# A change to a kernel

A Trainium2 kernel in raw Bass. Each change is traced through the code before it is run; then its result is given, and at the end why.

## The inputs

The reference program's inputs, by name, type and shape:

~~~text
x: float32 [64, 32, 512]
cond_128: float32 [64, 128]
fside_S_0: float32 [32]
L0_cond_W0: float32 [128, 128]
L0_cond_b0: float32 [128]
L0_cond_W1: float32 [128, 128]
L0_cond_b1: float32 [128]
L0_cond_W2: float32 [128, 8]
L0_cond_b2: float32 [8]
L0_cond_weight: float32 [8, 32, 32, 1]
L0_cond_bias_k: float32 [8, 32]
L0_attn_in_proj_w: float32 [10304, 512]
L0_attn_conv_weight: float32 [6144, 4]
L0_attn_conv_bias: float32 [6144]
L0_attn_dt_bias: float32 [64]
L0_attn_A_log: float32 [64]
L0_attn_D: float32 [64]
L0_attn_norm_weight: float32 [4096]
L0_attn_out_proj_w: float32 [512, 4096]
L0_cond2_weight: float32 [32, 8, 9]
L0_cond2_c_weight: float32 [32, 128]
L0_ffn_weight: float32 [512, 512]
L0_ffn_bias: float32 [512]
L0_ffn_centroids: float32 [64, 512]
L0_ffn_assignments: int32 [512]
~~~

## The kernel

This version passes the check below. Parts that the changes do not touch are left out, as marked.

~~~python
from contextlib import ExitStack
import concourse.bass as bass
from concourse import mybir
from concourse.alu_op_type import AluOpType as ALU
F32 = mybir.dt.float32
FR = mybir.dt.float32r
I32 = mybir.dt.int32
ACT = mybir.ActivationFunctionType
AX = mybir.AxisListType
NT = 16
NS = 32
XP = 520
RW = 3
RO = 2
C_ID, C_U, C_GM, C_WM, C_ONE, C_R, C_V, C_B4, C_T16, C_IOTA, C_END = 0, 128, 256, 384, 512, 640, 768, 800, 804, 820, 821
P_CW, P_CB, P_D, P_NW, P_B0, P_B1, P_DTB, P_AL, P_FS, P_END = 0, 192, 240, 272, 304, 305, 306, 307, 308, 309
ATANH = (0.3333333366025886, 0.19999853166420317, 0.14296178984803795, 0.10853288028800023, 0.11612164156967222)
GELU_IN = 128 + 128 + 64 + 8
class Queue:
    def __init__(self, book, step=1):
        self.items, self.book = [], book
    def wait(self, kind, key):
        self.items.append(("wait", kind, key))
    def op(self, fn, kind=None, key=None, step=1):
        if kind is not None:
            events = self.book.setdefault(kind, {})
            assert key not in events, (kind, key)
            events[key] = (len(events) + 1) * step
        self.items.append(("op", fn, kind, step))
    def emit(self, eng, sems):
        seen = {}
        for it in self.items:
            if it[0] == "wait":
                v = self.book[it[1]][it[2]]
                if seen.get(it[1], 0) < v:
                    eng.wait_ge(sems[it[1]], v)
                    seen[it[1]] = v
            else:
                ins = it[1](eng)
                if it[2] is not None:
                    ins.then_inc(sems[it[2]], it[3])
def adaln_attn_ffn_kernel(nc, x, emb, gin, b2, wbank, biask, w_in, w_dt, w_out, prm, cst, cw4, ctxw,
                          w_ffn, b_ffn, asg, x2s, out):
    ctx = ExitStack()
    with ctx:
        def sb(name, shape, dt=F32):
            return ctx.enter_context(nc.sbuf_tensor(name, shape, dt))
        acc = sb("acc", [128, NT, XP])
        xh = sb("xh", [128, 4, 1024], FR)
        xl = sb("xl", [128, 4, 1024], FR)
        wh = sb("wh", [128, 10, 512], FR)
        wl = sb("wl", [128, 10, 512], FR)
        oh = sb("oh", [128, 4, 512], FR)
        ol = sb("ol", [128, 4, 512], FR)
        yh = sb("yh", [128, 2, 512], FR)
        yl = sb("yl", [128, 2, 512], FR)
        uf = sb("uf", [128, 128], FR)
        avh = yh[:, :, :].rearrange("p b t -> p (b t)")
        avl = yl[:, :, :].rearrange("p b t -> p (b t)")
        ah = sb("ah", [128, 8, 64], FR)
        al = sb("al", [128, 8, 64], FR)
        wdh = sb("wdh", [128, 512], FR)
        wdl = sb("wdl", [128, 512], FR)
        dtt = sb("dtt", [128, 8, 64])
        rw = sb("rw", [128, RW, 512])
        ro = sb("ro", [128, RO, 512])
        pb = sb("pb", [128, 2, 512])
        cb = sb("cb", [128, 2, 512])
        big = sb("big", [128, 9216])
        xs = big[:, 0:2048].rearrange("p (j t) -> p j t", j=4)
        gate = big[:, 2048:4096].rearrange("p (j t) -> p j t", j=4)
        xsd = big[:, 4096:6144].rearrange("p (j t) -> p j t", j=4)
        Mb = big[:, 6144:8192].rearrange("p (b h q t) -> p b h q t", b=2, h=8, q=4)
        Bs = big[:, 8192:8704]
        Cs = big[:, 8704:9216]
        dtx = sb("dtx", [128, 2, 512])
        Lt = sb("Lt", [128, 1024])
        gmt = sb("gmt", [128, 2, 128])
        y = sb("y", [128, 2, 512])
        yq = sb("yq", [128, 512])
        yg = sb("yg", [128, 512])
        ysum = sb("ysum", [128, 256])
        yss = sb("yss", [128, 2, 128])
        vr = sb("vr", [128, 4])
        rs = sb("rs", [128, 4])
        mh = sb("mh", [128, 2])
        C = sb("C", [128, C_END])
        P = sb("P", [128, P_END])
        AW = sb("AW", [128, NT, 32])
        agb = sb("agb", [64, 32])
        bd2 = sb("bd", [128, 2, 128])
        ab2 = sb("ab", [64, 2, 128])
        sm = sb("sm", [64, 64])
        scol = sb("scol", [128, 2])
        gin_t = y[:, 0, 0:GELU_IN]
        w4 = sb("w4", [128, 3, 32])
        cxb = sb("cxb", [128, NT])
        s4 = sb("s4", [128, 8])
        pmx = sb("pmx", [128, 64])
        ex = sb("ex", [128, 2, 64])
        PS = ctx.enter_context(nc.psum_tensor("PS", [128, 8, 512], F32))
        PP, PT, PG, PY, PO = (0, 1), 2, 3, (4, 5), (6, 7)
        book = {}
        pe, act, dve, pool, sp = (Queue(book) for _ in range(5))
        ident = C[:, C_ID:C_ID + 128]
        f = lambda a: a.bitcast(F32)
        def bc(a, *shape):
            return a.to_broadcast(list(shape))
        sp.op(lambda e: e.dma_start(gin_t, gin), "ld_g", 0, 16)
        sp.op(lambda e: e.dma_start(C[:, :], cst), "ld_c", 0, 16)
        sp.op(lambda e: e.dma_start(P[:, :], prm), "ld_p", 0, 16)
        wb = pb[:, 0, 0:256].rearrange("p (o k) -> p o k", o=32)
        b2t, bkt = sm[:, 0:8], pb[0:8, 1, 0:32]
        sp.op(lambda e: e.dma_start(b2t, b2), "ld_b2", 0, 16)
        sp.op(lambda e: e.dma_start(pb[:, 0, 0:256], wbank), "ld_wb", 0, 16)
        sp.op(lambda e: e.dma_start(bkt, biask), "ld_bk", 0, 16)
        sp.op(lambda e: e.dma_start(cb[:, 0, :], w_dt), "ld_wd", 0, 16)
        sp.op(lambda e: e.dma_start(y[:, 1, 0:96], cw4), "ld_c4", 0, 16)
        sp.op(lambda e: e.dma_start(yq[:, 0:128], ctxw), "ld_cx", 0, 16)
        for c in range(4):
            sp.op(lambda e, c=c: e.dma_start(acc[:, 4 * c:4 * c + 4, 4:516], x[4 * c:4 * c + 4].rearrange("t p d -> p t d")),
                  f"ld_x{c}", 0, 16)
        def load_w(u, m):
            q = 10 * u + m
            if q >= RW:
                qq = q - RW
                sp.wait("w_lo", (qq // 10, qq % 10))
                sp.wait("w_hi", (qq // 10, qq % 10))
            sp.op(lambda e: e.dma_start(rw[:, q % RW, :], w_in[(10 * (u % 8) + m)]), f"ld_w{q % RW}", (u, m), 16)
        def load_o(u, j):
            q = 4 * u + j
            if q >= RO:
                qq = q - RO
                sp.wait("o_lo", (qq // 4, qq % 4))
                sp.wait("o_hi", (qq // 4, qq % 4))
            sp.op(lambda e: e.dma_start(ro[:, q % RO, :], w_out[4 * (u % 8) + j]), f"ld_o{q % RO}", (u, j), 16)
        def split_w_hi(u, m):
            q = 10 * u + m
            act.wait(f"ld_w{q % RW}", (u, m))
            if u >= 1:
                act.wait("proj", (2 * u - 1, m))
            act.op(lambda e: e.copy(wh[:, m, :], rw[:, q % RW, :]), "w_hi", (u, m))
        def split_w_lo(u, m):
            q = 10 * u + m
            pool.wait("w_hi", (u, m))
            pool.op(lambda e: e.tensor_tensor(wl[:, m, :], rw[:, q % RW, :], f(wh[:, m, :]), ALU.subtract), "w_lo", (u, m))
        def split_o_hi(u, j):
            q, c = 4 * u + j, P_NW + 4 * (u % 8) + j
            act.wait(f"ld_o{q % RO}", (u, j))
            if u >= 1:
                act.wait("O", (2 * u - 1, 3))
            act.op(lambda e: e.mul(oh[:, j, :], ro[:, q % RO, :], P[:, c:c + 1]), "o_hi", (u, j))
        def split_o_lo(u, j):
            q, c = 4 * u + j, P_NW + 4 * (u % 8) + j
            dve.wait("o_hi", (u, j))
            dve.op(lambda e: e.scalar_tensor_tensor(out=ol[:, j, :], in0=ro[:, q % RO, :], scalar=P[:, c:c + 1],
                                                    in1=f(oh[:, j, :]), op0=ALU.mult, op1=ALU.subtract), "o_lo", (u, j))
        dve.op(lambda e: e.memset(acc[:, :, 0:4], 0.0), "pad", 0)
        dve.op(lambda e: e.memset(acc[:, :, 516:520], 0.0), "pad", 1)
        dve.op(lambda e: e.memset(scol[:, 0:1], 1.0), "sc", 0)
        dve.op(lambda e: e.memset(scol[:, 1:2], -3.0e38), "sc", 1)
        dve.wait("sc", 1)
        dve.op(lambda e: e.memset(scol[64:128, 1:2], -120.0), "sc", 2)
        dve.op(lambda e: e.memset(mh[:, :], -0.5), "sc", 3)
        dve.wait("ld_c", 0)
        dve.op(lambda e: e.tensor_copy(uf[:, :], C[:, C_U:C_U + 128]), "uf", 0)
        W0, W1, eT, W2 = gin_t[:, 0:128], gin_t[:, 128:256], gin_t[:, 256:320], gin_t[:, 320:328]
        h1, h2 = yg[:, 0:64], yg[:, 64:128]
        pe.wait("ld_g", 0)
        pe.op(lambda e: e.matmul(PS[:, PT, 0:64], W0, eT, start=True, stop=True), "mlp", 0)
        act.wait("mlp", 0)
        act.wait("ld_p", 0)
        act.op(lambda e: e.activation(h1, PS[:, PT, 0:64], ACT.Gelu, bias=P[:, P_B0:P_B0 + 1]), "mlpa", 0)
        pe.wait("mlpa", 0)
        pe.op(lambda e: e.matmul(PS[:, PG, 0:64], W1, h1, start=True, stop=True), "mlp", 1)
        act.wait("mlp", 1)
        act.op(lambda e: e.activation(h2, PS[:, PG, 0:64], ACT.Gelu, bias=P[:, P_B1:P_B1 + 1]), "mlpa", 1)
        pe.wait("mlpa", 1)
        pe.op(lambda e: e.matmul(PS[0:64, PT, 0:8], h2, W2, start=True, stop=True), "mlp", 2)
        dve.wait("mlp", 2)
        dve.wait("ld_b2", 0)
        lg, eb, att, nm1, sm1, rc1 = sm[:, 8:16], sm[:, 16:24], sm[:, 24:32], sm[:, 32:33], sm[:, 33:34], sm[:, 34:35]
        dve.op(lambda e: e.tensor_tensor(lg, PS[0:64, PT, 0:8], b2t, ALU.add), "sx", 0)
        dve.wait("sx", 0)
        dve.op(lambda e: e.tensor_reduce(nm1, lg, AX.X, ALU.max, negate=True), "sx", 1)
# ... lines 186 to 199 left out
        pe.op(lambda e: e.transpose(PS[0:8, PY[1], 0:64], att, C[0:64, C_ID:C_ID + 64]), "mix", 1)
        attr = big[:, 4096:4224].rearrange("p (t k) -> p t k", t=16)
        attT = pb[0:8, 1, 64:128]
        dve.wait("mix", 0)
        dve.op(lambda e: e.tensor_copy(big[:, 4096:4224], PS[:, PY[0], 0:128]), "mx", 0)
        dve.wait("mix", 1)
        dve.op(lambda e: e.tensor_copy(attT, PS[0:8, PY[1], 0:64]), "mx", 1)
# ... lines 207 to 209 left out
        dve.op(lambda e: e.tensor_copy(agb[:, :], PS[0:64, PG, 64:96]), "mx", 2)
        dve.wait("ld_wb", 0)
        dve.wait("mx", 0)
        def mixing_weights(c):
            tmp = big[:, 1024 * c:1024 * c + 1024].rearrange("p (t o k) -> p t o k", t=4, o=32)
            dve.op(lambda e, c=c, tmp=tmp: e.tensor_tensor(
                tmp, bc(attr[:, 4 * c:4 * c + 4, :].rearrange("p t (o k) -> p t o k", o=1), 128, 4, 32, 8),
                bc(wb.rearrange("p (u o) k -> p u o k", u=1), 128, 4, 32, 8), ALU.mult), "mxa", c)
            dve.wait("mxa", c)
            dve.op(lambda e, c=c, tmp=tmp: e.tensor_reduce(AW[:, 4 * c:4 * c + 4, :], tmp, AX.X, ALU.add), "aw", c)
        mixing_weights(0)
        dve.wait("ld_c4", 0)
        dve.op(lambda e: e.tensor_tensor(w4[:, :, :].rearrange("p q o -> p (q o)"), y[:, 1, 0:96], C[:, C_WM:C_WM + 96],
# ... lines 223 to 246 left out
        def X_bank(T):
            return (PT, PO[0], PO[1], PY[1])[T] if T < 4 else PT
        def X_dve(T):
            bd, ab = bd2[:, T % 2, :], ab2[:, T % 2, :]
            if T >= 2:
                dve.wait("X", T - 2)
            dve.wait("aw", T // 4)
            dve.op(lambda e: e.tensor_tensor(
                bd.rearrange("p (b o) -> p b o", b=4), bc(AW[:, T:T + 1, :], 128, 4, 32),
                bc(C[:, C_B4:C_B4 + 4].rearrange("p (b o) -> p b o", o=1), 128, 4, 32), ALU.mult), "bd", T)
            dve.wait("mx", 2)
            dve.op(lambda e: e.tensor_tensor(
                ab.rearrange("p (b o) -> p b o", b=4), bc(agb[:, :].rearrange("p (u o) -> p u o", u=1), 64, 4, 32),
                bc(C[0:64, C_ID + 4 * T:C_ID + 4 * T + 4].rearrange("p (b o) -> p b o", o=1), 64, 4, 32), ALU.mult), "ab", T)
        def X_pe(T, free):
            bd, ab, bank = bd2[:, T % 2, :], ab2[:, T % 2, :], X_bank(T)
            pe.wait("bd", T)
            pe.wait("ab", T)
            pe.wait(f"ld_x{T // 4}", 0)
            for w in free:
                pe.wait(*w)
            for k in range(4):
                pe.op(lambda e, k=k: e.matmul(PS[:, bank, 128 * k:128 * k + 128], acc[:, T, 4 + 128 * k:132 + 128 * k],
                                              bd, start=True, stop=False))
                fn = lambda e, k=k: e.matmul(PS[:, bank, 128 * k:128 * k + 128], C[0:64, C_ONE:C_ONE + 128], ab,
                                             start=False, stop=True)
                pe.op(fn, "X", T) if k == 3 else pe.op(fn)
        def X_split(T, dst_h=None):
            a = 128 * (T % 8)
            src = PS[:, X_bank(T), :].rearrange("p (k t) -> p k t", k=4)
            act.wait("X", T)
            act.op(lambda e: e.copy(xh[:, :, a:a + 128], src), "xh", T)
            dve.wait("xh", T)
            dve.op(lambda e: e.tensor_tensor(xl[:, :, a:a + 128], src, f(xh[:, :, a:a + 128]), ALU.subtract), "xl", T)
        def D_pe(b):
            a = 512 * (b % 2)
            pe.wait("wd", 0)
            pe.wait("wdl", 0)
            pe.wait("xl", 4 * b + 3)
            n = 0
            for k in range(4):
                for w, v in ((wdh, xh), (wdh, xl), (wdl, xh)):
                    fn = lambda e, k=k, w=w, v=v, n=n: e.matmul(PS[:, PT, :], w[:, 128 * k:128 * k + 128], v[:, k, a:a + 512],
                                                                start=(n == 0), stop=(n == 11))
                    pe.op(fn, "D", b) if n == 11 else pe.op(fn)
                    n += 1
        v0, v1, v2, v3 = y[:, 0, :], y[:, 1, :], yq[:, :], yg[:, :]
        def D_chain(b, n=None):
            count = [0]
            def step(fn):
                if count[0]:
                    dve.wait("dch", (b, count[0] - 1))
                dve.op(fn, "dch", (b, count[0]))
                count[0] += 1
            def first():
                act.wait("D", b)
                if b == 0:
                    act.wait("cx", 0)
                    act.wait("cxm", 2)
                    act.wait("w4", 0)
                else:
                    act.wait("DT", b - 1)
                    if n >= 1:
                        act.wait("yl", (n - 1, 3))
                        act.wait("ys1", (n - 1, 3))
                act.op(lambda e: e.activation(v0, PS[:, PT, :], ACT.Identity, bias=P[:, P_DTB:P_DTB + 1]), "dv", b)
                dve.wait("dv", b)
                step(lambda e: e.scalar_tensor_tensor(out=v1, in0=v0, scalar=-1.0, in1=v0, op0=ALU.mult, op1=ALU.min))
                act.wait("dch", (b, 0))
                act.op(lambda e: e.activation(v2, v1, ACT.Exp), "de", b)
                act.op(lambda e: e.activation(v0, v0, ACT.Relu), "dre", b)
                dve.wait("de", b)
            def last():
                dve.wait("al", 1)
                dve.wait("dch", (b, count[0] - 1))
                dve.op(lambda e: e.tensor_scalar(v1, v3, scol[:, 0:1], scol[:, 1:2], ALU.mult, ALU.max), "dsp", b)
            def plus_max():
                dve.wait("dre", b)
                step(lambda e: e.scalar_tensor_tensor(out=v3, in0=v3, scalar=2.0, in1=v0, op0=ALU.mult, op1=ALU.add))
            fns = [lambda e: e.tensor_scalar(v1, v2, 2.0, None, ALU.add),
                   lambda e: e.reciprocal(v3, v1),
                   lambda e: e.tensor_tensor(v1, v2, v3, ALU.mult),
                   lambda e: e.tensor_tensor(v2, v1, v1, ALU.mult),
                   lambda e: e.tensor_scalar(v3, v2, ATANH[4], None, ALU.mult)]
            fns += [lambda e, c=c: e.scalar_tensor_tensor(out=v3, in0=v3, scalar=c, in1=v2, op0=ALU.add, op1=ALU.mult)
                    for c in ATANH[3::-1]]
            fns.append(lambda e: e.scalar_tensor_tensor(out=v3, in0=v3, scalar=1.0, in1=v1, op0=ALU.add, op1=ALU.mult))
            return [first] + [lambda fn=fn: step(fn) for fn in fns] + [plus_max, last]
        def DT_pe(b, free):
            pe.wait("dsp", b)
            pe.wait("dv", b)
            for w in free:
                pe.wait(*w)
            for i in range(4):
                fn = lambda e, i=i: e.transpose(PS[:, PO[0], 128 * i:128 * i + 128], v1[:, 128 * i:128 * i + 128], ident)
                pe.op(fn, "DT", b) if i == 3 else pe.op(fn)
        def DT_split(b):
            a = 4 * (b % 2)
            src = PS[:, PO[0], :].rearrange("p (i c) -> p i c", i=4)
            act.wait("DT", b)
            act.op(lambda e: e.copy(dtt[:, a:a + 4, :], src[:, :, 0:64]), "dtt", b)
            act.op(lambda e: e.copy(ah[:, a:a + 4, :], src[:, :, 64:128]), "ah", b)
            dve.wait("ah", b)
            dve.op(lambda e: e.tensor_tensor(al[:, a:a + 4, :], src[:, :, 64:128], f(ah[:, a:a + 4, :]), ALU.subtract), "alo", b)
        shared = [("mx", 2)]
        def who(n):
            return n // 16, (n % 16) // 2, n % 2
        def proj(n, m):
            half, g, tb = who(n)
            u, q, a = n // 2, 10 * n + m, 512 * (n % 2)
            pe.wait("w_hi", (u, m))
            pe.wait("w_lo", (u, m))
            pe.wait("xl", 4 * (2 * half + tb) + 3)
            if q >= 2:
                pe.wait("ev", divmod(q - 2, 10))
            bank = PP[q % 2]
            i = 0
            for k in range(4):
                for w, v in ((wh, xh), (wh, xl), (wl, xh)):
                    fn = lambda e, k=k, w=w, v=v, i=i: e.matmul(PS[:, bank, :], w[:, m, 128 * k:128 * k + 128],
                                                                v[:, k, a:a + 512], start=(i == 0), stop=(i == 11))
                    pe.op(fn, "proj", (n, m)) if i == 11 else pe.op(fn)
                    i += 1
        def evac(n, m):
            half, g, tb = who(n)
            q = 10 * n + m
            bank = PP[q % 2]
            act.wait("proj", (n, m))
            if m < 6:
                z = 6 * n + m
                if z >= 2:
                    act.wait("tap", (*divmod(z - 2, 6), 2))
                    act.wait("silu", divmod(z - 2, 6))
                c = 6 * g + m
                if z == 0:
                    act.wait("mx", 1)
                    act.wait("aw", 3)
                    act.wait("wd", 0)
                    act.wait("mix", 2)
                if z == 1 or z == 0:
                    act.wait("wdl", 0)
                act.op(lambda e: e.copy(pb[:, z % 2, :], PS[:, bank, :]), "pc", (n, m))
                act.op(lambda e: e.activation(cb[:, z % 2, :], PS[:, bank, :], ACT.Identity, bias=P[:, P_CB + c:P_CB + c + 1],
                                              scale=P[:, P_CW + 4 * c + 3:P_CW + 4 * c + 4]), "ev", (n, m))
            else:
                if n >= 1:
                    act.wait("yg", (n - 1, 3))
                act.op(lambda e: e.activation(gate[:, m - 6, :], PS[:, bank, :], ACT.Silu), "ev", (n, m))
        def taps(n, m):
            half, g, tb = who(n)
            z, c = 6 * n + m, 6 * g + m
            cv = cb[:, z % 2, :].rearrange("p (s t) -> p s t", t=32)
            pv = pb[:, z % 2, :].rearrange("p (s t) -> p s t", t=32)
            dve.wait("ev", (n, m))
            for i, d in enumerate((1, 2, 3)):
                w = P[:, P_CW + 4 * c + 3 - d:P_CW + 4 * c + 4 - d]
                dve.op(lambda e, d=d, w=w: e.scalar_tensor_tensor(out=cv[:, :, d:32], in0=pv[:, :, 0:32 - d], scalar=w,
                                                                  in1=cv[:, :, d:32], op0=ALU.mult, op1=ALU.add),
                       "tap", (n, m, i))
                if i < 2:
                    dve.wait("tap", (n, m, i))
        def silu(n, m):
            z = 6 * n + m
            act.wait("tap", (n, m, 2))
            if m < 2:
                if n >= 1:
                    act.wait("G", (n - 1, 3))
                dst = (Bs, Cs)[m]
            else:
                if n >= 1:
                    act.wait("T", (n - 1, 3))
                    act.wait("xsd", (n - 1, 3))
                dst = xs[:, m - 2, :]
            act.op(lambda e: e.activation(dst, cb[:, z % 2, :], ACT.Silu), "silu", (n, m))
        def xsd_op(n, j):
            half, g, tb = who(n)
            act.wait("silu", (n, 2 + j))
            if n >= 1:
                act.wait("y", (n - 1, 3))
            c = P_D + 4 * g + j
            act.op(lambda e: e.mul(xsd[:, j, :], xs[:, j, :], P[:, c:c + 1]), "xsd", (n, j))
        def av(n):
            half, g, tb = who(n)
            b = 2 * half + tb
            pool.wait("dtt", b)
            pool.wait("ah", b)
            pool.wait("alo", b)
            if n >= 1:
                pool.wait("O", (n - 1, 3))
            for src, dst, kind in ((ah, avh, "avh"), (al, avl, "avl")):
                pool.op(lambda e, src=src, dst=dst: e.tensor_tensor(
                    dst.rearrange("p (i h t) -> p i h t", i=4, h=8),
                    bc(f(src[:, 4 * tb:4 * tb + 4, 8 * g:8 * g + 8]).rearrange("p i (h o) -> p i h o", o=1), 128, 4, 8, 32),
                    bc(C[:, C_V:C_V + 32].rearrange("p (a b t) -> p a b t", a=1, b=1), 128, 4, 8, 32), ALU.mult), kind, n)
        def seg(n):
            pe.wait("avh", n)
            pe.wait("avl", n)
            pe.wait("uf", 0)
            if n == 0:
                pe.wait("alo", 0)
            for r in range(2):
                if n >= 1:
                    pe.wait("acc", (n - 1, 2 + r))
                pe.op(lambda e, r=r: e.matmul(PS[:, PO[r], :], uf[:, :], avh[:, 512 * r:512 * r + 512], start=True, stop=False))
                pe.op(lambda e, r=r: e.matmul(PS[:, PO[r], :], uf[:, :], avl[:, 512 * r:512 * r + 512], start=False, stop=True),
                      "seg", (n, r))
        def expo(n):
            for r in range(2):
                act.wait("seg", (n, r))
                if n >= 1:
                    act.wait("M", (n - 1, 3))
                act.op(lambda e, r=r: e.activation(Lt[:, 512 * r:512 * r + 512], PS[:, PO[r], :], ACT.Exp), "L", (n, r))
        def A(n, i):
            z, a = 4 * n + i, 128 * i
            if i == 0 and n in block_at:
                pe.wait("dv", block_at[n])
            for m in range(6):
                pe.wait("silu", (n, m))
            if z >= 1:
                pe.wait("dtx", divmod(z - 1, 4))
            if z == 0:
                pe.wait("alo", 0)
            for j in range(4):
                fn = lambda e, j=j: e.transpose(PS[:, PT, 128 * j:128 * j + 128], xs[:, j, a:a + 128], ident)
                pe.op(fn, "T", (n, i)) if j == 3 else pe.op(fn)
            pe.wait(*shared[0])
            shared[0] = ("Gm", (n, i))
            pe.op(lambda e: e.matmul(PS[:, PG, 128 * (i % 2):128 * (i % 2) + 128], Bs[:, a:a + 128], Cs[:, a:a + 128],
                                     start=True, stop=True), "G", (n, i))
        def A_dve(n, i):
            half, g, tb = who(n)
            z, r = 4 * n + i, i % 2
            dve.wait("T", (n, i))
            dve.wait("dtt", 2 * half + tb)
            if z >= 2:
                dve.wait("Y", divmod(z - 2, 4))
            dve.op(lambda e: e.tensor_tensor(
                dtx[:, r, :].rearrange("p (h c) -> p h c", h=8), PS[:, PT, :].rearrange("p (h c) -> p h c", h=8),
                bc(dtt[:, 4 * tb + i, 8 * g:8 * g + 8].rearrange("p (h o) -> p h o", o=1), 128, 8, 64), ALU.mult), "dtx", (n, i))
            dve.wait("G", (n, i))
            if z >= 2:
                dve.wait("M", divmod(z - 2, 4))
            dve.op(lambda e: e.tensor_tensor(gmt[:, r, :], PS[:, PG, 128 * r:128 * r + 128], C[:, C_GM:C_GM + 128], ALU.mult),
                   "Gm", (n, i))
        def M_dve(n, i):
            r = i % 2
            if i >= 2 or n >= 1:
                dve.wait("Y", divmod(4 * n + i - 2, 4))
            dve.wait("L", (n, i // 2))
            dve.wait("Gm", (n, i))
            dve.op(lambda e: e.tensor_tensor(
                Mb[:, r], bc(Lt[:, 256 * i:256 * i + 256].rearrange("p (h o t) -> p h o t", h=8, o=1), 128, 8, 4, 32),
                bc(gmt[:, r, :].rearrange("p (o q t) -> p o q t", o=1, q=4), 128, 8, 4, 32), ALU.mult), "M", (n, i))
        def Y(n, i):
            z, r = 4 * n + i, i % 2
            pe.wait("M", (n, i))
            pe.wait("dtx", (n, i))
            if z >= 2:
                pe.wait("y", divmod(z - 2, 4))
            for h in range(8):
                c = 64 * (h % 2)
                fn = lambda e, h=h, c=c: e.matmul(PS[c:c + 64, PY[r], 128 * (h // 2):128 * (h // 2) + 128],
                                                  dtx[:, r, 64 * h:64 * h + 64], Mb[:, r, h], start=True, stop=True)
                pe.op(fn, "Y", (n, i)) if h == 7 else pe.op(fn)
        def y_dve(n, i):
            z, r, a = 4 * n + i, i % 2, 128 * i
            dve.wait("Y", (n, i))
            for j in range(4):
                dve.wait("xsd", (n, j))
            if n in block_at and i == 0:
                dve.wait("DT", block_at[n])
            if z == 0:
                dve.wait("DT", 0)
            if z >= 2:
                dve.wait("yq", divmod(z - 2, 4))
                dve.wait("yg", divmod(z - 2, 4))
            dve.op(lambda e: e.tensor_tensor(y[:, r, :].rearrange("p (j t) -> p j t", j=4),
                                             PS[:, PY[r], :].rearrange("p (j t) -> p j t", j=4),
# ... lines 525 to 528 left out
            if z >= 1:
                dve.wait("yl", divmod(z - 1, 4))
            dve.op(lambda e: e.tensor_tensor(yg[:, :].rearrange("p (j t) -> p j t", j=4),
                                             y[:, r, :].rearrange("p (j t) -> p j t", j=4),
                                             gate[:, :, a:a + 128], ALU.mult), "yg", (n, i))
        def y_act(n, i):
            z, r = 4 * n + i, i % 2
            act.wait("y", (n, i))
            if n in block_at and i == 0:
                act.wait("dsp", block_at[n])
            if z >= 1:
                act.wait("ys1", divmod(z - 1, 4))
            act.op(lambda e: e.activation(yq[:, :], y[:, r, :], ACT.Square), "yq", (n, i))
            act.wait("yg", (n, i))
            act.wait("seg", (n, 1))
            if z >= 2:
                act.wait("O", divmod(z - 2, 4))
            act.op(lambda e: e.copy(yh[:, r, :], yg[:, :]), "yh", (n, i))
        def y_pool(n, i):
            z, r = 4 * n + i, i % 2
            pool.wait("yq", (n, i))
            if z >= 1:
                pool.wait("ys2", divmod(z - 1, 4))
            pool.op(lambda e: e.tensor_tensor(ysum[:, :], yq[:, 0:256], yq[:, 256:512], ALU.add), "ys1", (n, i))
            pool.wait("ys1", (n, i))
            if z >= 2:
                pool.wait("S", divmod(z - 2, 4))
            pool.op(lambda e: e.tensor_tensor(yss[:, r, :], ysum[:, 0:128], ysum[:, 128:256], ALU.add), "ys2", (n, i))
            pool.wait("yh", (n, i))
            pool.op(lambda e: e.tensor_tensor(yl[:, r, :], yg[:, :], f(yh[:, r, :]), ALU.subtract), "yl", (n, i))
        def S(n, i):
            z, r = 4 * n + i, i % 2
            pe.wait("ys2", (n, i))
            pe.wait(*shared[0])
            shared[0] = ("var", (n, i))
            pe.op(lambda e: e.matmul(PS[:, PG, 256 + 128 * r:384 + 128 * r], yss[:, r, :], C[:, C_ONE:C_ONE + 128],
                                     start=True, stop=True), "S", (n, i))
        def rstd_dve(n, i):
            z, r = 4 * n + i, i % 2
            dve.wait("S", (n, i))
            if z >= 4:
                dve.wait("rs", divmod(z - 4, 4))
            dve.op(lambda e: e.tensor_scalar(vr[:, i:i + 1], PS[:, PG, 256 + 128 * r:257 + 128 * r], 1.0 / 512.0, 1e-5,
                                             ALU.mult, ALU.add), "var", (n, i))
        def rstd_pool(n, i):
            z = 4 * n + i
            pool.wait("var", (n, i))
            pool.wait("sc", 3)
            if z >= 4:
                pool.wait("acc", divmod(z - 4, 4))
            pool.op(lambda e: e.tensor_tensor(rs[:, i:i + 1], vr[:, i:i + 1], mh[:, 0:1], ALU.pow), "rs", (n, i))
        def O(n, i):
            z, r, u = 4 * n + i, i % 2, n // 2
            pe.wait("yh", (n, i))
            pe.wait("yl", (n, i))
            pe.wait("o_lo", (u, 3))
            if i < 2:
                pe.wait("L", (n, i))
            if i == 0 and n in block_at:
                pe.wait("ah", block_at[n])
                pe.wait("alo", block_at[n])
            if z >= 2:
                pe.wait("acc", divmod(z - 2, 4))
            q = 0
            for j in range(4):
                for v, w in ((yh, oh), (yh, ol), (yl, oh)):
                    fn = lambda e, j=j, v=v, w=w, q=q: e.matmul(PS[:, PO[r], :], v[:, r, 128 * j:128 * j + 128], w[:, j, :],
                                                                start=(q == 0), stop=(q == 11))
                    pe.op(fn, "O", (n, i)) if q == 11 else pe.op(fn)
                    q += 1
        def add_out(n, i):
            half, g, tb = who(n)
            T, r = 8 * half + 4 * tb + i, i % 2
            dve.wait("O", (n, i))
            dve.wait("rs", (n, i))
            dve.wait("X", T)
            if n >= 2 and g >= 1:
                dve.wait("acc", (n - 2, i))
            dve.op(lambda e: e.scalar_tensor_tensor(out=acc[:, T, 4:516], in0=PS[:, PO[r], :], scalar=rs[:, i:i + 1],
                                                    in1=acc[:, T, 4:516], op0=ALU.mult, op1=ALU.add), "acc", (n, i))
        X_dve(0)
        for T in range(4):
            if T < 3:
                X_dve(T + 1)
            X_pe(T, [("mx", 1)] if T else [("sx", 0)])
            X_split(T)
        for c in range(1, 4):
            mixing_weights(c)
        D_pe(0)
        for m in range(3):
            split_w_hi(0, m)
            split_w_lo(0, m)
        for go in D_chain(0):
            go()
        for m in range(3, 10):
            split_w_hi(0, m)
            split_w_lo(0, m)
        block_at = {0: 1, 15: 2, 16: 3}
        def X_tile(T, n):
            free = [("xl", T - 1), ("dv", (T - 1) // 4)] if T % 4 == 0 else [("xl", T - 1)]
            if n >= 1:
                free.append(("dtx", (n - 1, 3)))
            X_pe(T, free)
            X_split(T)
        def stage(n):
            real, prev = n < NS, n >= 1
            b = block_at.get(n)
            chain = []
            for m in range(10 if real else 7):
                if prev:
                    if 2 <= m <= 5:
                        rstd_dve(n - 1, m - 2)
                        rstd_pool(n - 1, m - 2)
                    if m <= 3:
                        y_dve(n - 1, m)
                        y_act(n - 1, m)
                        y_pool(n - 1, m)
                    if m <= 1:
                        A_dve(n - 1, m + 2)
                        M_dve(n - 1, m + 2)
                    if 3 <= m <= 5 or (m == 6 and real):
                        add_out(n - 1, m - 3)
                    if m == 5 and not real:
                        add_out(n - 1, 3)
                if real:
                    if m == (6 if n == 0 else 5):
                        av(n)
                    if m == 8:
                        A_dve(n, 0)
                    if m == 9:
                        A_dve(n, 1)
                        M_dve(n, 0)
                        M_dve(n, 1)
                if b is not None and 1 <= m <= 4:
                    X_dve(4 * b + m - 1)
                if real:
                    proj(n, m)
                    evac(n, m)
                    if m < 6:
                        taps(n, m)
                    if 1 <= m <= 6:
                        silu(n, m - 1)
                    if m == 6:
                        xsd_op(n, 0)
                        xsd_op(n, 1)
                    if m in (7, 8):
                        xsd_op(n, m - 5)
                    if n % 2 == 0 and 5 <= m <= 8:
                        split_o_hi(n // 2, m - 5)
                    if n % 2 == 0 and m >= 6:
                        split_o_lo(n // 2, m - 6)
                    if n % 2 == 1 and n < NS - 1:
                        split_w_hi(n // 2 + 1, m)
                        split_w_lo(n // 2 + 1, m)
                for _ in range(4 if m < 9 else len(chain)):
                    if chain:
                        chain.pop(0)()
                if n == 0 and m == 3:
                    DT_pe(0, [])
                    DT_split(0)
                if b is not None:
                    if 1 <= m <= 4:
                        X_tile(4 * b + m - 1, n)
                    if m == 5:
                        D_pe(b)
                        chain.extend(D_chain(b, n))
                if prev:
                    if m <= 2:
                        Y(n - 1, m + 1)
                    if 1 <= m <= 4:
                        O(n - 1, m - 1)
                        S(n - 1, m - 1)
                if real:
                    if m == 7:
                        seg(n)
                        expo(n)
                    if m >= 7:
                        A(n, m - 7)
                    if m == 9:
                        Y(n, 0)
                        if b is not None:
                            DT_pe(b, [("L", (n, 0))])
                            DT_split(b)
                if prev and m == 0:
                    A(n - 1, 3)
                if n == NS:
                    if m == 4:
                        one_hot()
                    if m <= 3:
                        weights2(m)
                    if m >= 2:
                        second(m - 2)
        end_n = NS - 1
        def last_acc(T):
            return ("acc", (16 * (T // 8) + 14 + (T // 4) % 2, T % 4))
        def store_x2(T):
            sp.wait(*last_acc(T))
            sp.wait("pad", 1)
            sp.op(lambda e: e.dma_start(x2s[T], acc[:, T, :]), f"sx{T // 4}", T, 16)
        def G_of(T):
            w = (wh, wl)[(T % 4) // 2][:, :, :].rearrange("p a b -> p (a b)").bitcast(F32)
            return w[:, 2068 * (T % 2):2068 * (T % 2) + 2068].rearrange("p (b c) -> p b c", b=4)
        def load_G(T):
            sp.wait(f"sx{T // 4}", 4 * (T // 4) + 3)
            if T < 4:
                sp.wait("proj", (end_n, 4 if T % 2 == 0 else 8))
            else:
                sp.wait("cv", T - 4)
            for j in range(4):
                src = bass.AP(x2s.tensor, T * 128 * XP + j, [[XP, 32], [32 * XP, 4], [1, 517]])
                sp.op(lambda e, j=j, src=src: e.dma_start(G_of(T)[32 * j:32 * j + 32], src), f"ld_G{T % 4}", (T, j), 16)
        xhf = xh[:, :, :].rearrange("p a b -> p (a b)")
        xlf = xl[:, :, :].rearrange("p a b -> p (a b)")
        fh = xhf[:, 0:2304].rearrange("p (k c) -> p k c", k=4)
        fl = xlf[:, 0:2304].rearrange("p (k c) -> p k c", k=4)
        rwf = rw[:, :, :].rearrange("p a b -> p (a b)")
        rof = ro[:, :, :].rearrange("p a b -> p (a b)")
        raws = (rwf[:, 0:576], rwf[:, 576:1152], rof[:, 0:576], rwf[:, 0:576])
        bB = pb[:, :, :].rearrange("p a b -> p (a b)")[:, 0:576]
        asi, asf, ohf = xs[0:64, 2, :].bitcast(I32), xs[0:64, 3, :], Lt[0:64, 0:512]
        def x3_slot(f32r, T):
            return f32r[:, 2304 + 512 * (T % 3):2816 + 512 * (T % 3)]
        for u in range(16):
            if u == 0:
                for m in range(10):
                    load_w(0, m)
            for j in range(4):
                load_o(u, j)
# ... lines 757 to 781 left out
        def weights2(k):
            act.wait(f"ld_f{k}", 0)
            act.wait("proj", (end_n, 9))
            act.op(lambda e: e.copy(fh[:, k, :], raws[k]), "fh", k)
            pool.wait("fh", k)
            pool.op(lambda e: e.tensor_tensor(fl[:, k, :], raws[k], f(fh[:, k, :]), ALU.subtract), "fl", k)
        def one_hot():
            dve.wait("ld_as", 0)
            dve.op(lambda e: e.tensor_copy(asf, asi), "oh0", 0)
            dve.wait("oh0", 0)
            dve.wait("M", (end_n, 3))
            dve.op(lambda e: e.tensor_scalar(ohf, asf, C[0:64, C_IOTA:C_IOTA + 1], None, ALU.is_equal), "oh1", 0)
            dve.op(lambda e: e.memset(pmx[:, :], 0.0), "pm", -1)
        spots = [big[:, 2048 + 512 * T:2560 + 512 * T] for T in range(14)] + [dtx[:, 0, :], dtx[:, 1, :]]
        qs = sb("qs", [128, NT])
        def conv2(T):
            bank = PP[T % 2]
            pe.wait(f"ld_G{T % 4}", (T, 3))
            if T >= 2:
                pe.wait("x3", T - 2)
            else:
                pe.wait("ev", (end_n, 8 + T))
            G = G_of(T)
            for q, off in enumerate((0, 4, 5)):
                for b in range(4):
                    fn = lambda e, q=q, b=b, off=off: e.matmul(PS[32 * b:32 * b + 32, bank, :], w4[:, q, :],
                                                               G[:, b, off:off + 512], start=(q == 0), stop=(q == 2))
                    pe.op(fn, "cv", T) if (q == 2 and b == 3) else pe.op(fn)
        def x3_act(T):
            act.wait("cv", T)
            if T >= 2:
                act.wait("xt", T - 2)
            else:
                act.wait("T", (end_n, 3))
            act.op(lambda e: e.activation(xs[:, T % 2, :], PS[:, PP[T % 2], :], ACT.Identity, bias=cxb[:, T:T + 1]), "x3", T)
        def turn(T):
            pe.wait("x3", T)
            if T >= 1:
                pe.wait("x3l", T - 1)
            else:
                pe.wait("dtx", (end_n, 3))
            for k in range(4):
                fn = lambda e, k=k: e.transpose(PS[:, PT, 128 * k:128 * k + 128], xs[:, T % 2, 128 * k:128 * k + 128], ident)
                pe.op(fn, "xt", T) if k == 3 else pe.op(fn)
        def x3_split(T):
            act.wait("xt", T)
            if T >= 3:
                act.wait("ff", T - 3)
            act.op(lambda e: e.copy(x3_slot(xhf, T), PS[:, PT, :]), "x3h", T)
            dve.wait("x3h", T)
            dve.op(lambda e: e.tensor_tensor(x3_slot(xlf, T), PS[:, PT, :], f(x3_slot(xhf, T)), ALU.subtract), "x3l", T)
        def ffn(T):
# ... lines 834 to 836 left out
            if T >= 2:
                pe.wait("dn", (T - 2, 1))
            else:
                pe.wait("y" if T == 0 else "acc", (end_n, 3))
            for c in range(2):
                q = 0
                for k in range(4):
                    for v, w in ((xhf, fh), (xhf, fl), (xlf, fh)):
                        fn = lambda e, k=k, v=v, w=w, q=q, c=c: e.matmul(
                            PS[:, banks[c], 0:288], x3_slot(v, T)[:, 128 * k:128 * k + 128],
                            w[:, k, 288 * c:288 * c + 288], start=(q == 0), stop=(q == 11))
                        pe.op(fn, "ff", T) if (q == 11 and c == 1) else pe.op(fn)
                        q += 1
        def ffn_ops(T):
# ... lines 851 to 925 left out
        sems = {k: ctx.enter_context(nc.semaphore("s_" + k)) for k in book}
# ... lines 927 to 932 left out
def kernel(x, cond_128, fside_S_0, L0_cond_W0, L0_cond_b0, L0_cond_W1, L0_cond_b1, L0_cond_W2, L0_cond_b2,
# ... lines 934 to 939 left out
    A = np.asarray
# ... lines 941 to 944 left out
    b2 = np.tile(A(L0_cond_b2)[None, :], (64, 1))
    wbank = np.tile(A(L0_cond_weight)[..., 0].transpose(2, 1, 0).reshape(32, 256), (4, 1))
    wi = A(L0_attn_in_proj_w)
    def lay(rows):
        return wi[rows].T.reshape(4, 128, 128).transpose(1, 0, 2).reshape(128, 512)
# ... lines 950 to 963 left out
    dtb = np.tile(A(L0_attn_dt_bias), 2)[:, None]
    alog = np.tile(A(L0_attn_A_log), 2)[:, None]
    prm = cat([cwp, cbp, Dp, nw, A(L0_cond_b0)[:, None], A(L0_cond_b1)[:, None], dtb, alog, np.tile(A(fside_S_0), 4)[:, None]], axis=1)
# ... lines 967 to 984 left out
    wt = np.tile(w2.transpose(1, 2, 0), (4, 1, 1))
    cw4 = np.concatenate([np.stack([wt[:, j], wt[:, 4 + j], wt[:, 8]], axis=1) for j in range(4)]).reshape(128, 96)
    ctxw = np.tile(A(L0_cond2_c_weight).T, (1, 4))
    w_ffn = cat([A(L0_ffn_weight).T, A(L0_ffn_centroids).T], axis=1).reshape(4, 128, 576)
    b_ffn = np.tile(cat([A(L0_ffn_bias), np.zeros(64, np.float32)])[None, :], (128, 1))
    asg = np.tile(A(L0_ffn_assignments)[None, :], (64, 1))
    arrays = dict(x=xa, emb=embT, gin=gin, b2=b2, wbank=wbank, biask=A(L0_cond_bias_k), w_in=w_in, w_dt=w_dt, w_out=w_out,
                  prm=prm, cst=cst, cw4=cw4, ctxw=ctxw, w_ffn=w_ffn, b_ffn=b_ffn, asg=asg)
    nc = bacc.Bacc("TRN2", target_bir_lowering=False, num_devices=1, dynamic_dma_scratch_size=1024)
    maps, args = {}, []
    for name, a in arrays.items():
        a = np.ascontiguousarray(a)
        maps[f"in_{name}"] = a
        args.append(nc.dram_tensor(f"in_{name}", a.shape, mybir.dt.from_np(a.dtype), kind="ExternalInput").ap())
    o = nc.dram_tensor("out_x", (16, 128, 512), F32, kind="ExternalOutput").ap()
    x2s = nc.dram_tensor("x2s", (16, 128, XP), F32, kind="Internal").ap()
# ... lines 1001 to 1004 left out
~~~

## The check

Each version is built for the chip and then run in the instruction-level simulator with its race detector on. The run must end, and the outputs must be finite and agree with the reference within bounds. A version can fail by a data race, a semaphore race, a deadlock, NaN or inf, wrong values, a read of memory that it has not written, or a refusal by the build. The simulator fills memory that was never written with NaN and refuses most reads of bytes that still belong to an earlier tile.

## Change 1, to the kernel above

~~~diff
--- before.py
+++ after.py
@@ -109,10 +109,10 @@
         sp.op(lambda e: e.dma_start(gin_t, gin), "ld_g", 0, 16)
         sp.op(lambda e: e.dma_start(C[:, :], cst), "ld_c", 0, 16)
         sp.op(lambda e: e.dma_start(P[:, :], prm), "ld_p", 0, 16)
-        wb = pb[:, 0, 0:256].rearrange("p (o k) -> p o k", o=32)
+        wb = big[:, 4224:4480].rearrange("p (o k) -> p o k", o=32)
         b2t, bkt = sm[:, 0:8], pb[0:8, 1, 0:32]
         sp.op(lambda e: e.dma_start(b2t, b2), "ld_b2", 0, 16)
-        sp.op(lambda e: e.dma_start(pb[:, 0, 0:256], wbank), "ld_wb", 0, 16)
+        sp.op(lambda e: e.dma_start(big[:, 4224:4480], wbank), "ld_wb", 0, 16)
         sp.op(lambda e: e.dma_start(bkt, biask), "ld_bk", 0, 16)
         sp.op(lambda e: e.dma_start(cb[:, 0, :], w_dt), "ld_wd", 0, 16)
         sp.op(lambda e: e.dma_start(y[:, 1, 0:96], cw4), "ld_c4", 0, 16)
@@ -380,7 +380,7 @@
                 c = 6 * g + m
                 if z == 0:
                     act.wait("mx", 1)
-                    act.wait("aw", 3)
+                    act.wait("aw", 1)
                     act.wait("wd", 0)
                     act.wait("mix", 2)
                 if z == 1 or z == 0:
@@ -389,8 +389,7 @@
                 act.op(lambda e: e.activation(cb[:, z % 2, :], PS[:, bank, :], ACT.Identity, bias=P[:, P_CB + c:P_CB + c + 1],
                                               scale=P[:, P_CW + 4 * c + 3:P_CW + 4 * c + 4]), "ev", (n, m))
             else:
-                if n >= 1:
-                    act.wait("yg", (n - 1, 3))
+                act.wait(*(("yg", (n - 1, 3)) if n >= 1 else ("aw", 3)))
                 act.op(lambda e: e.activation(gate[:, m - 6, :], PS[:, bank, :], ACT.Silu), "ev", (n, m))
         def taps(n, m):
             half, g, tb = who(n)
@@ -421,8 +420,7 @@
         def xsd_op(n, j):
             half, g, tb = who(n)
             act.wait("silu", (n, 2 + j))
-            if n >= 1:
-                act.wait("y", (n - 1, 3))
+            act.wait(*(("y", (n - 1, 3)) if n >= 1 else ("aw", 3)))
             c = P_D + 4 * g + j
             act.op(lambda e: e.mul(xsd[:, j, :], xs[:, j, :], P[:, c:c + 1]), "xsd", (n, j))
         def av(n):
@@ -612,17 +610,12 @@
                 X_dve(T + 1)
             X_pe(T, [("mx", 1)] if T else [("sx", 0)])
             X_split(T)
-        for c in range(1, 4):
-            mixing_weights(c)
+        mixing_weights(1)
         D_pe(0)
-        for m in range(3):
+        for m in range(10):
             split_w_hi(0, m)
             split_w_lo(0, m)
-        for go in D_chain(0):
-            go()
-        for m in range(3, 10):
-            split_w_hi(0, m)
-            split_w_lo(0, m)
+        pace = (4, 4, 4, 4, 0, 4, 4, 2, 1, 9)
         block_at = {0: 1, 15: 2, 16: 3}
         def X_tile(T, n):
             free = [("xl", T - 1), ("dv", (T - 1) // 4)] if T % 4 == 0 else [("xl", T - 1)]
@@ -633,7 +626,7 @@
         def stage(n):
             real, prev = n < NS, n >= 1
             b = block_at.get(n)
-            chain = []
+            chain = D_chain(0) if n == 0 else []
             for m in range(10 if real else 7):
                 if prev:
                     if 2 <= m <= 5:
@@ -680,10 +673,12 @@
                     if n % 2 == 1 and n < NS - 1:
                         split_w_hi(n // 2 + 1, m)
                         split_w_lo(n // 2 + 1, m)
-                for _ in range(4 if m < 9 else len(chain)):
+                for _ in range(pace[m]):
                     if chain:
                         chain.pop(0)()
-                if n == 0 and m == 3:
+                if n == 0 and m in (2, 3):
+                    mixing_weights(m)
+                if n == 0 and m == 4:
                     DT_pe(0, [])
                     DT_split(0)
                 if b is not None:
~~~

### Trace

**Step 1. Hunks in order.**
- `wb` and its DMA `ld_wb` move from `pb[:, 0, 0:256]` to `big[:, 4224:4480]`. That is inside `xsd[:, 0, :]` (4096:4608).
- `evac`, z == 0: `("aw", 3)` becomes `("aw", 1)`.
- `evac`, gate branch: for n = 0 it gains a wait on `("aw", 3)`.
- `xsd_op`: for n = 0 it gains a wait on `("aw", 3)`.
- Prologue: only `mixing_weights(1)` stays, all ten weight splits come together, and `D_chain(0)` leaves.
- `stage`: stage 0 starts with `chain = D_chain(0)`, and `pace` sets the pops per m. `mixing_weights(2)` and `(3)` run at m = 2 and 3. `DT_pe(0)` and `DT_split(0)` move from m = 3 to m = 4. This touches `y`, `yq`, `yg`, PT and PO[0].

**Step 2. The new home of `wb`.** Its neighbour `attr` is 4096:4224, written by `mx` 0, so `wb` starts exactly where that ends. The temporaries are 1024c to 1024c+1024, so c = 3 ends at 4096 and none reach `wb`. The first printed reader is `mixing_weights(0)`, behind `dve.wait("ld_wb", 0)`. The full increment of 16 is awaited, which the Trainium skill's "DMA: Bandwidth & Descriptors" requires before data counts as landed. The next printed writer is `xsd_op(0, 0)`, which now waits on `aw` 3. The reduce of c = 3 follows the multiply that reads `wb` and `attr` through `mxa` 3, so the bytes are dead by then. Some lines in 186 to 246 are left out; whether they use columns 4224:4480 cannot be told.

**Step 3. Does `aw` 1 suffice for the early writers?** Temporaries 0 and 1 occupy 0:2048, exactly `xs`. `silu(0, 2)` at m = 3 is the first write of `xs`, and ACT has passed `act.wait("aw", 1)` in `evac(0, 0)`. Temporaries 2 and 3 occupy 2048:4096, exactly `gate`. The first gate write is `evac(0, 6)`, behind `aw` 3. `silu(0, 0)` and `silu(0, 1)` write 8192:9216, beyond all temporaries. `pb[:, 0]` no longer holds `wb`, so `evac(0, 0)` needs nothing from `aw` for it. All are closed.

**Step 4. Other waits lost with the move.** Formerly ACT ran `first()` of chain 0 before `evac(0, 0)`, so the waits on `D` 0, `cx`, `cxm` 2 and `w4` stood ahead of it. Could the write of `pb` or `cb` now outrun an old reader? `cb[:, 0]` holds `w_dt`; z = 0 waits `wd` and `wdl`. `bkt` and `attT` in `pb[0:8, 1]` are covered by `mix` 2 and `mx` 1. `cw4` lies in `y[:, 1]` and `ctxw` in `yq`; `first()` still waits `cx`, `cxm` and `w4` before the chain writes those. No printed reader remains exposed.

**Step 5. Count of chain pops.** The list is `first`, ten functions (5 + 4 + 1), `plus_max`, `last`: 13. Stage 0 pops 4 at m = 0, 1 and 2 (12), and `last` at m = 3. `DT_pe(0)` at m = 4 therefore follows `dsp` 0. At m = 5 four pops are offered to an empty list, then `D_chain(1, 0)` is appended. The pops are 4 at m = 6, 2 at m = 7, 1 at m = 8, leaving 6; nine are allowed at m = 9. `DT_pe(1)` follows in the same m. Stages 15 and 16 count the same. Stage 32 runs m = 0 to 6, within `pace`.

**Step 6. PT in stage 0.** `D_pe(0)` fills PT. `X_tile(4, 0)` at m = 1 has `free = [("xl", 3), ("dv", 0)]`, and `dv` 0 is ACT's read of that result, queued at m = 0. Tiles 5, 6 and 7 wait `xl` 4, 5 and 6. `D_pe(1)` waits `xl` 7. `A(0, 0)` at m = 7 waits `dv` 1, queued on ACT at m = 6. No overwrite and no collision appears.

**Step 7. PO[0].** X tile 1 used it; PE has waited `xl` 3, and DVE waited `xh` before each `xl`, so both reads are over. `DT_pe(0)` writes at m = 4. `av(0)` at m = 6 waits `dtt`, `ah` and `alo` 0, and `seg(0)` at m = 7 waits `avh` and `avl`. Then `DT_pe(1)` waits `("L", (0, 0))`, the reader of the segment result. Closed.

**Step 8. Scratch reuse between chains 0 and 1.** `first()` for b = 1 waits `("DT", 0)`, which follows `dsp` 0, so `v0` and `v1` are free. ACT's write of `v2` waits `dch` (1, 0), above every count of chain 0. In stage 1, `y_dve(0, 0)` waits `("DT", 1)` and `y_act` waits `dsp` 1, so `y`, `yq` and `yg` are released. In stage 15, chain 2 waits `yl` (14, 3) and `ys1` (14, 3), both queued at m = 3, before its pops at m = 6.

**Step 9. Is there a cycle?** At m = 0 DVE does `taps(0, 0)`, then waits `dv` 0. ACT reaches `dv` 0 after `evac(0, 0)`, which needs `proj(0, 0)` and `aw` 1. `mixing_weights(1)` is ahead on DVE and the projection needs only `w_hi`, `w_lo` and `xl` 3. Next, ACT waits `dch` (0, 0), the DVE operation just behind `dv` 0. `silu(0, 0)` needs `tap` (0, 0, 2), already ahead on DVE. At m = 4 PE waits `dsp` 0, queued on DVE at m = 3 after `taps(0, 3)`; its `ev` (0, 3) is ahead on ACT and `proj(0, 3)` ahead on PE. `evac(0, 6)` waits `aw` 3, queued on DVE at m = 3. `last` needs `al` 1; its printed lines are missing, but `stage` does not print any increment of it that could stand later.

The ten splits: ACT's `w_hi` (0, 3) needs load 3, which waits `w_lo` (0, 0) on Pool and `w_hi` (0, 0), both behind nothing from stage 0. The same holds to m = 9. No cycle.

**Step 10. `AW` readers and semaphore order.** X tiles 4 to 7 in stage 0 need `aw` 1, present before the stage. Tiles 8 to 11 need `aw` 2 at stage 15, long after m = 2 of stage 0. All `aw` increments come from DVE in registered order 0, 1, 2, 3, and `mxa` likewise, so each value names one event. Inside a mixing call, `dve.wait("mxa", c)` guards the same-engine read; the Trainium skill's VectorE page warns that DRAIN alone does not make it safe.

**Step 11. Forecast.** No fault follows from the printed lines. The riskiest new access is the late `mixing_weights(3)`, reading `attr` and `wb` inside `xsd` and writing inside `gate` while stage 0 runs. The `("aw", 3)` waits in `evac` and `xsd_op` close it. The remaining doubt is the left-out setup lines that may touch `big[:, 4224:4480]`. The version should pass.

Verdict before the run: it passes the check (chance of passing: 88 in 100).

### Result

The version passed the check.

## Why change 1 passed

A near version deadlocked:

~~~text
DeadlockException: Deadlock detected!
simulate(): machine quiescent with 9 timeline(s) still parked — deadlock:
  Core 0: ACT waits for DVE, DVE waits for ACT.
  Core 0: ACT is stuck at I-11341 (EventSemaphore, just before kernel.py:388): s_aw (Sem123) is 2 and must be >= 4. DVE I-14644 (TensorReduce, kernel.py:219) would add 1, but comes 30 instructions after I-14590, where DVE is stuck; 1 more instruction would add to it.
  Core 0: DVE is stuck at I-14590 (TensorScalarPtr, kernel.py:403): s_ev (Sem159) is 0 and must be >= 1. ACT I-11344 (Activation, kernel.py:389) would add 1, but comes 3 instructions after I-11341, where ACT is stuck; 319 more instructions would add to it.
[cut]
~~~

From that version to this one:

~~~diff
--- before.py
+++ after.py
@@ -110,8 +110,8 @@
         sp.op(lambda e: e.dma_start(C[:, :], cst), "ld_c", 0, 16)
         sp.op(lambda e: e.dma_start(P[:, :], prm), "ld_p", 0, 16)
-        wb = pb[:, 0, 0:256].rearrange("p (o k) -> p o k", o=32)
+        wb = big[:, 4224:4480].rearrange("p (o k) -> p o k", o=32)
         b2t, bkt = sm[:, 0:8], pb[0:8, 1, 0:32]
         sp.op(lambda e: e.dma_start(b2t, b2), "ld_b2", 0, 16)
-        sp.op(lambda e: e.dma_start(pb[:, 0, 0:256], wbank), "ld_wb", 0, 16)
+        sp.op(lambda e: e.dma_start(big[:, 4224:4480], wbank), "ld_wb", 0, 16)
         sp.op(lambda e: e.dma_start(bkt, biask), "ld_bk", 0, 16)
         sp.op(lambda e: e.dma_start(cb[:, 0, :], w_dt), "ld_wd", 0, 16)
@@ -381,5 +381,5 @@
                 if z == 0:
                     act.wait("mx", 1)
-                    act.wait("aw", 3)
+                    act.wait("aw", 1)
                     act.wait("wd", 0)
                     act.wait("mix", 2)
@@ -390,6 +390,5 @@
                                               scale=P[:, P_CW + 4 * c + 3:P_CW + 4 * c + 4]), "ev", (n, m))
             else:
-                if n >= 1:
-                    act.wait("yg", (n - 1, 3))
+                act.wait(*(("yg", (n - 1, 3)) if n >= 1 else ("aw", 3)))
                 act.op(lambda e: e.activation(gate[:, m - 6, :], PS[:, bank, :], ACT.Silu), "ev", (n, m))
         def taps(n, m):
@@ -422,6 +421,5 @@
             half, g, tb = who(n)
             act.wait("silu", (n, 2 + j))
-            if n >= 1:
-                act.wait("y", (n - 1, 3))
+            act.wait(*(("y", (n - 1, 3)) if n >= 1 else ("aw", 3)))
             c = P_D + 4 * g + j
             act.op(lambda e: e.mul(xsd[:, j, :], xs[:, j, :], P[:, c:c + 1]), "xsd", (n, j))
~~~

The weak point is stage 0. `mixing_weights(2)` and `mixing_weights(3)` now sit on DVE behind `taps(0, 0)`, which needs `ev` (0, 0) from ACT. `evac(0, 0)` must therefore ask only for a reduction queued ahead of the stage: `act.wait("aw", 1)`.

The near version kept `act.wait("aw", 3)`. Its message shows `s_aw` at 2 where 4 is required. The missing `TensorReduce` comes after DVE's stuck I-14590, which waits for `s_ev` to reach 1, and ACT's `Activation` that raises it comes after ACT's stuck I-11341. This is a two-queue cycle.

A weaker wait alone would expose data. `evac(0, 0)` writes `pb[:, 0, :]`, where the old `wb` would still be read by groups 2 and 3 (not run). Moving `wb` to `big[:, 4224:4480]` removes that. The new place and `attr` lie in `xsd[:, 0, :]`, and temporaries 2 and 3 fill `gate` (2048:4096), so the `("aw", 3)` waits move to `xsd_op` and the gate branch of `evac`. Both come after stage 0's m = 3, where the last reduction is queued. Temporaries 0 and 1 fill `xs` and are finished at `aw` 1.

The rule comes from the code and the message: an in-order queue must not wait for an increment that stands, on the other queue, behind a consumer of what the first queue issues only after that wait.

The trace in hindsight. The forecast was right. Step 9 decided it: `evac(0, 0)` needs only `aw` 1, and `aw` 3 is queued at m = 3, ahead of `evac(0, 6)`. Steps 2 and 3 close the overlaps in `big`. The recount agrees: 13 chain entries, pops of 4, 4, 4, 1 in stage 0, and 4, 2, 1, 6 for chain 1. 

Step 2 left open the hidden users of columns 4224:4480, step 4 leaned on `mix` 2 for readers not printed, and step 9 on `al` 1. The pass settles these for the simulator: no race there and no cycle. It settles nothing about the chip.

To carry over. When work is moved from a prologue into interleaved stages, check each wait on its last event against what now stands ahead of that event on the producing queue. If the wait is weakened, move the full wait to the first writer of every buffer the late work still uses, and relocate any input the early writer overwrites.
